# A change to a kernel

A Trainium2 kernel in raw Bass. Each change is traced through the code before it is run; then its result is given, and at the end why.

## The inputs

From the reference program:

~~~python
kernel_name = 'mk_flamingo_gated_d1_seqx_r4_f274e8'
~~~

The reference program's inputs, by name, type and shape:

~~~text
x: float32 [4, 512, 256]
ctx_1024: float32 [4, 512, 256]
g_xattn: float32 [1]
g_ffn: float32 [1]
L0_xattn_igate_kernel: float32 [768, 4]
L0_xattn_igate_bias: float32 [4]
L0_xattn_fgate_kernel: float32 [768, 4]
L0_xattn_fgate_bias: float32 [4]
L0_xattn_outnorm_scale: float32 [256]
L0_ffn_gate_w: float32 [9, 256]
L0_ffn_dyn_gate_w: float32 [8, 128, 256]
L0_ffn_dyn_up_w: float32 [8, 128, 256]
L0_ffn_dyn_down_w: float32 [8, 256, 128]
L0_ffn_sh_gate_w: float32 [1, 512, 256]
L0_ffn_sh_up_w: float32 [1, 512, 256]
L0_ffn_sh_down_w: float32 [1, 256, 512]
~~~

## The kernel

This version passes the check below. Parts that the changes do not touch are left out, as marked.

~~~python
import concourse.bass as bass
from concourse import mybir
from contextlib import ExitStack
def gated_mlstm_moe_block(nc, A, out):
    fp32, f32r, bf16, i32 = (mybir.dt.float32, mybir.dt.float32r, mybir.dt.bfloat16, mybir.dt.int32)
    ALU = mybir.AluOpType
    ACT = mybir.ActivationFunctionType
    AX = mybir.AxisListType
    P = 128
    B, SEQ, HD = 4, 512, 256
    NH, DH = 4, 64
    DA = DH + 1
    NC = SEQ // P
    NT = B * NC
    T = B * SEQ
    KH = HD // P
    E, EI = 8, 128
    SI = 512
    IC = SI // P
    CAP = 320
    EJ = 3
    EROWS = [128, 128, 64]
# ... lines 23 to 28 stand in the diff
    with ctx:
        def sb(name, shape, dt=fp32):
            return ctx.enter_context(nc.sbuf_tensor(name, shape, dt))
        def sem(name):
            return ctx.enter_context(nc.semaphore(name))
        def bank(name):
            return ctx.enter_context(nc.psum_tensor(name, [P, 512], fp32))
        def order(h):
            return (h % 2) * 2 + h // 2
        def bc(ap, axis, n):
            ap = ap.unsqueeze(axis)
            shape = list(ap.shape)
            shape[axis] = n
            return ap.to_broadcast(shape)
        xs = sb("xs", [P, NT, HD])
        v_aug = sb("v_aug", [P, NT, NH, DA])
        kT = sb("kT", [P, KH, T])
        qT = sb("qT", [P, KH, T])
        x2T = sb("x2T", [P, KH, T])
        normed = sb("normed", [P, 2, NC, HD])
        wgu_sh = sb("wgu_sh", [P, 2, KH, SI])
        wd_sh = sb("wd_sh", [P, IC, HD])
        wgu_dyn = sb("wgu_dyn", [P, 2, E, KH, EI])
# ... lines 52 to 58 stand in the diff
        out_scale = sb("out_scale", [P, HD])
        ident = sb("ident", [P, P])
# ... lines 61 to 64 left out
        iota1 = sb("iota1", [P, P], bf16)
# ... lines 66 to 76 left out
        m_half = sb("m_half", [P, 16])
# ... lines 78 to 86 stand in the diff
        dr = sb("dr", [P, NC, NH, P], f32r)
        u_t = sb("u_t", [P, NC, B, NH])
        w_t = sb("w_t", [P, NC, B, NH])
        n_t = sb("n_t", [P, NC, B, NH])
# ... lines 91 to 100 stand in the diff
        st_s = sb("st_s", [P, 16])
# ... lines 102 to 104 left out
        mean = sb("mean", [P, 16])
        var_eps = sb("var_eps", [P, 16])
        rstd = sb("rstd", [P, 16])
        den = sb("den", [P, 16])
# ... lines 109 to 114 stand in the diff
        lsh = sb("lsh", [P, NC, E])
# ... lines 116 to 123 left out
        before = sb("before", [P, NC, E])
# ... lines 125 to 135 left out
        t9 = sb("t9", [P, NC, E + 1])
        e9 = sb("e9", [P, NC, E + 1])
# ... lines 138 to 140 left out
        pk = sb("pk", [P, NC * E])
        onehot = sb("onehot", [P, NC * E, P], bf16)
        val = sb("val", [P, NT * E, NV], bf16)
# ... lines 144 to 146 left out
        slot_w = sb("slot_w", [P, E * EJ])
# ... lines 148 to 154 stand in the diff
        xg = k_flat[:, 0:n_xg].rearrange("p (r j h) -> p r j h", r=XR, j=EJ)
        xgT = k_flat[:, n_xg:n_xg + 2 * KH * CAP].rearrange("p (r k s) -> p r k s", r=2, k=KH)
        ys = q_flat[:, 0:n_ys].rearrange("p (r j h) -> p r j h", r=YR, j=EJ)
        act_d = q_flat[:, n_ys:n_ys + 2 * CAP].rearrange("p (r s) -> p r s", r=2)
# ... lines 159 to 177 stand in the diff
        small_in = sem("small_in")
# ... lines 179 to 185 left out
        gate_w_ready = sem("gate_w_ready")
# ... lines 187 to 194 stand in the diff
        cols_psum, cols_ready = sem("cols_psum"), sem("cols_ready")
        d_psum, dexp_ready = sem("d_psum"), sem("dexp_ready")
        scores_psum = sem("scores_psum")
        c_ready, far_ready, near_psum = sem("c_ready"), sem("far_ready"), sem("near_psum")
# ... lines 199 to 212 stand in the diff
        slots_ready = sem("slots_ready")
# ... lines 214 to 220 left out
        @block.sync
# ... lines 222 to 235 stand in the diff
                    sp.dma_start(out_v[b - 1], xs[:, (b - 1) * NC:b * NC, :]).then_inc(o_stored[b - 1], 16)
            sp.wait_ge(o_ready, NC * B)
            sp.dma_start(out_v[B - 1], xs[:, (B - 1) * NC:B * NC, :]).then_inc(o_stored[B - 1], 16)
            for b in range(B):
                sp.wait_ge(x2_stored[b], 16)
                sp.wait_ge(o_stored[b], 16)
            sp.wait_ge(added, 16 * E * EJ)
        @block.gpsimd
        def _(pool):
            done = [0]
            def step(ins):
                done[0] += 1
                ins.then_inc(pool_step, 1)
                pool.wait_ge(pool_step, done[0])
# ... lines 250 to 265 left out
            pool.affine_select(out=tri_b[:, :], in_=tri_b[:, :], compare_op=ALU.is_ge, fill=0.0, base=0,
                               pattern=[[1, P]], channel_multiplier=-1)
            pool.affine_select(out=causal_b[:, :, :], in_=causal_b[:, :, :], compare_op=ALU.is_ge, fill=NEG, base=0,
                               pattern=[[0, NH], [1, P]], channel_multiplier=-1)
            pool.affine_select(out=tri_e[:, :, :], in_=tri_e[:, :, :], compare_op=ALU.is_gt, fill=0.0, base=0,
# ... lines 271 to 280 stand in the diff
                pool.tensor_tensor(rstd[:, 0:m], var_eps[:, 0:m], m_half[:, 0:m], ALU.pow).then_inc(signal, 1)
# ... lines 282 to 287 left out
            def add_x(b):
                pool.wait_ge(z_ready, b + 1)
                if b == 0:
                    pool.wait_ge(tanh_ready, 1)
                z = heads[:, b % 2, :, :, 0:DH]
# ... lines 293 to 310 stand in the diff
            def gather(e):
                if e >= XR:
                    pool.wait_ge(xgT_psum, e - XR + 1)
                for j in range(EJ):
                    pool.indirect_dma_start(
                        out=xg[0:EROWS[j], e % XR, j, :], out_offset=None, in_=x2_dram[:, :],
                        in_offset=bass.IndirectOffsetOnAxis(ap=slot_g[0:EROWS[j], e * EJ + j:e * EJ + j + 1], axis=0),
                        bounds_check=T - 1, oob_is_err=False).then_inc(gathered[e % XR], 16)
# ... lines 319 to 340 left out
        def _(act):
            done = [0]
            def step(ins):
                done[0] += 1
# ... lines 345 to 360 stand in the diff
            act.activation(n_row[:, :], mld[:, :], ACT.Exp, scale=-1.0)
# ... lines 362 to 368 left out
            act.wait_ge(small_in, 16 * 5)
            act.activation(tanh_g[:, :], g_pair[:, :], ACT.Tanh).then_inc(tanh_ready, 1)
            def decay(n):
                act.wait_ge(d_psum, n + 1)
# ... lines 373 to 378 stand in the diff
                    act.copy(x2T[:, k, b * SEQ:(b + 1) * SEQ], t_ps[:, :]).then_inc(x2T_ready, 1)
            def copy_route(b):
                act.wait_ge(route_psum, b + 1)
                if b >= 2:
# ... lines 383 to 411 stand in the diff
                    act.wait_ge(du_psum, e - 1)
                act.copy(xgT[:, e % 2, 0, :], s0_ps[:, 0:CAP])
                act.copy(xgT[:, e % 2, 1, :], d_ps[:, 0:CAP]).then_inc(xgT_ready, 1)
# ... lines 415 to 423 left out
            for e in range(E + 1):
                if e < E:
# ... lines 426 to 429 left out
                    act.activation(sig[:, e % 2, 0:CAP], g_ps[:, 0:CAP], ACT.Tanh, scale=0.5).then_inc(dsig_ready, 1)
                if e >= 1:
                    weigh(e - 1)
# ... lines 433 to 439 stand in the diff
                        pe.wait_ge(qT_act if k == 0 else qT_dve, b)
                    for c in range(NC):
# ... lines 442 to 464 stand in the diff
                    pe.transpose(dst[:, c * P:(c + 1) * P], row[:, c * P:(c + 1) * P], ident[:, :])
            pe.wait_ge(decsel_ready, 1)
            pe.matmul(y_ps[:, 0:B * 2 * NC], par_sel[:, :], dec_sel[:, :, :, :].rearrange("p b a c -> p (b a c)"),
# ... lines 468 to 474 stand in the diff
                tok = slice(n * P, (n + 1) * P)
# ... lines 476 to 484 left out
                for h in range(NH):
                    g = slice(DH * (h % 2), DH * (h % 2) + DH)
                    i = h // 2
                    last = pe.matmul(qk_ps[h % 2][:, i * P:(i + 1) * P], kT[g, i, tok], qT[g, i, tok],
# ... lines 489 to 498 stand in the diff
                    pe.wait_ge(c_ready, n + 1)
                    pe.wait_ge(state_ready, n + 1)
# ... lines 501 to 505 left out
                if n + 1 < NT:
                    pe.wait_ge(uv_ready, n + 2)
                    for h in range(NH):
                        g = slice(DH * (h % 2), DH * (h % 2) + DH)
                        last = pe.matmul(kv_ps[g, h // 2, :], v_aug[:, n + 1, h, 0:DH], uv[:, (n + 1) % 2, h, :],
# ... lines 511 to 517 stand in the diff
                    if k >= 1:
                        pe.wait_ge(x2T_ready, KH * b + k)
                    for c in range(NC):
                        last = pe.transpose(t_ps[:, c * P:(c + 1) * P], normed[:, b % 2, c, k * P:(k + 1) * P],
                                            ident[:, :])
                    last.then_inc(x2T_psum, 1)
# ... lines 524 to 531 left out
            def count(b):
# ... lines 533 to 539 left out
# ... lines 540 to 545 stand in the diff
                        m = c * E + e
                        last = pe.matmul(slots_ps[:, e * EJ * NV:(e + 1) * EJ * NV], onehot[:, m, :],
                                         val_j[:, m, :, :].rearrange("p j v -> p (j v)"),
# ... lines 549 to 567 stand in the diff
                    last = pe.matmul(y_ps[:, 0:HD], act_sh[:, b % 2, i, c * P:(c + 1) * P], wd_sh[:, i, :],
                                     start=(i == 0), stop=(i == IC - 1))
                last.then_inc(y_psum, 1)
            for it in range(B + 3):
                for j in range(NC):
# ... lines 573 to 592 stand in the diff
# ... lines 593 to 627 left out
        def _(dve):
            done = [0]
            def step(ins):
                done[0] += 1
                ins.then_inc(dve_step, 1)
                dve.wait_ge(dve_step, done[0])
            def variance(m, width, eps, ready):
# ... lines 635 to 639 left out
# ... lines 640 to 645 stand in the diff
                    last = dve.bn_stats(st[:, c, :], xs[:, b * NC + c, :])
# ... lines 647 to 650 left out
                if b >= 2:
                    dve.wait_ge(qT_psum, KH * (b - 1))
                for c in range(NC):
# ... lines 654 to 663 stand in the diff
# ... lines 664 to 672 left out
# ... lines 673 to 698 stand in the diff
            dve.tensor_tensor(mld[:, :], cs[:, :], m_row[:, :], ALU.add)
            dve.tensor_scalar(negm[:, :], m_row[:, :], -1.0, None, ALU.mult).then_inc(mrow_ready, 1)
# ... lines 701 to 730 left out
            def decay_scores(n):
# ... lines 732 to 736 left out
                for a in range(2):
                    m = slice(a * 2 * P, (a + 1) * 2 * P)
                    last = dve.scalar_tensor_tensor(out=cmat[:, n % 2, m], in0=qk_ps[a], scalar=QSCALE,
# ... lines 740 to 748 stand in the diff
            def new_state(n):
                b, c = divmod(n, NC)
                dve.wait_ge(near_psum, n + 1)
# ... lines 752 to 764 stand in the diff
# ... lines 765 to 773 left out
            def head_stats(b):
# ... lines 775 to 788 left out
# ... lines 789 to 801 stand in the diff
                    last = dve.bn_stats(st[:, c, :], xs[:, b * NC + c, :])
                step(last)
                variance(NC, HD, 1e-5, None)
# ... lines 805 to 816 stand in the diff
# ... lines 817 to 819 left out
                dve.tensor_tensor(lsh[:, :, :], lg, bc(lmax[:, :], 2, E), ALU.subtract).then_inc(lsh_ready, 1)
# ... lines 821 to 862 left out
            def capacity(b):
                dve.wait_ge(csum_psum, b + 1)
                dve.tensor_copy(pos[:, :, :], csum_ps).then_inc(csum_read, 1)
                dve.wait_ge(csum_read, b + 1)
                step(dve.tensor_scalar(l9[:, :, 0:E], pos[:, :, :], float(CAP), None, ALU.is_le))
                step(dve.tensor_tensor(keep9[:, :, 0:E], l9[:, :, 0:E], valid[:, :, :], ALU.mult))
                step(dve.tensor_scalar(l9[:, :, :], keep9[:, :, :], -NEG, NEG, ALU.mult, ALU.add))
# ... lines 870 to 875 stand in the diff
                step(dve.scalar_tensor_tensor(out=tile_j[:, :], in0=pf, scalar=float(2 * P), in1=tile_j[:, :],
# ... lines 877 to 884 stand in the diff
                dve.tensor_reduce(rsum[:, :], e9[:, :, :], AX.X, ALU.add)
                step(dve.tensor_reduce(sdyn[:, :], e9[:, :, 0:E], AX.X, ALU.add))
                step(dve.reciprocal(rsum[:, :], rsum[:, :]))
                step(dve.tensor_scalar(rsum[:, :], rsum[:, :], half_gf[:, :], None, ALU.mult))
                dve.tensor_tensor(w_shared[:, b * NC:(b + 1) * NC], e9[:, :, E], rsum[:, :], ALU.mult)
                step(dve.tensor_tensor(sdyn[:, :], sdyn[:, :], rsum[:, :], ALU.mult))
                step(dve.tensor_tensor(rw[:, :, :], rw[:, :, :], bc(sdyn[:, :], 2, E), ALU.mult))
                step(dve.tensor_tensor(rw[:, :, :], rw[:, :, :], kf, ALU.mult))
                rf = rw[:, :, :].rearrange("p c e -> p (c e)")
                vb = val[:, b * NC * E:(b + 1) * NC * E, :]
                if b >= 1:
                    dve.wait_ge(slots_psum, b)
                step(dve.tensor_copy(vb[:, :, 2], rf))
                step(dve.tensor_tensor(res[:, :], rf, vb[:, :, 2], ALU.subtract))
                step(dve.tensor_copy(vb[:, :, 3], res[:, :]))
                step(dve.tensor_tensor(res[:, :], res[:, :], vb[:, :, 3], ALU.subtract))
# ... lines 901 to 924 stand in the diff
                dve.scalar_tensor_tensor(out=xs[:, n, :], in0=y_ps[:, 0:HD], scalar=w_shared[:, n:n + 1],
                                         in1=xs[:, n, :], op0=ALU.mult, op1=ALU.add).then_inc(o_ready, 1)
# ... lines 927 to 955 stand in the diff
# ... lines 956 to 972 left out
def kernel(**inputs):
# ... lines 974 to 976 left out
    a = {k: np.asarray(v) for k, v in inputs.items()}
# ... lines 978 to 1006 stand in the diff
~~~

## The check

Each version is built for the chip and then run in the instruction-level simulator with its race detector on. The run must end, and the outputs must be finite and agree with the reference within bounds. A version can fail by a data race, a semaphore race, a deadlock, NaN or inf, wrong values, a read of memory that it has not written, or a refusal by the build. The simulator fills memory that was never written with NaN and refuses most reads of bytes that still belong to an earlier tile.

## Change 1, to the kernel above

~~~diff
--- before.py
+++ after.py
@@ -23,6 +23,8 @@
     NV = 5
     XR, YR = 3, 2
     EMPTY = 4096.0
+    HS = SEQ // 2
+    NG = IC * 2
     QSCALE = float(DH) ** -0.5
     NEG = -1.0e30
     ctx = ExitStack()
@@ -52,7 +54,8 @@
         wd_dyn = sb("wd_dyn", [P, E, HD])
         w_route = sb("w_route", [P, KH, E + 1])
         w_gates = sb("w_gates", [P, 3 * KH, 2 * NH])
-        b_gates = sb("b_gates", [P, 2 * NH])
+        b_rows = sb("b_rows", [P, 2])
+        w_rows = sb("w_rows", [P, 2 * KH, 2, 8, NH])
         g_pair = sb("g_pair", [P, 2])
         tanh_g = sb("tanh_g", [P, 2])
         half_gf = sb("half_gf", [P, 1])
@@ -78,9 +81,9 @@
         act_sh = sb("act_sh", [P, 2, IC, SEQ])
         fmin, fabs, fexp, u_row, w_row, n_row, av, av_lo = (act_sh[:, i // IC, i % IC, :] for i in range(2 * IC))
         ones_row, av_hi = fexp, fabs.bitcast(f32r)
-        a_row = sb("a_row", [P, SEQ])
+        sig = sb("sig", [P, 2, SEQ])
+        a_row, negm = sig[:, 0, :], sig[:, 1, :]
         m_row = sb("m_row", [P, SEQ])
-        negm = sb("negm", [P, SEQ])
         dec_row = sb("dec_row", [P, NC])
         dec_sel = sb("dec_sel", [P, B, 2, NC])
         dl = sb("dl", [P, SEQ], f32r)
@@ -91,10 +94,10 @@
         dec_t = sb("dec_t", [P, B, 2, NC])
         dexp = sb("dexp", [P, 2, NH * P])
         cmat = sb("cmat", [P, 2, NH * P])
-        gate_tok = dexp[:, :, :].rearrange("p q (c r) -> p q c r", c=NC)
+        gi_row, gf_row = dexp[:, 0, :], dexp[:, 1, :]
         cs, mld = cmat[:, 0, :], cmat[:, 1, :]
         uv = sb("uv", [P, 2, NH, DA])
-        state = sb("state", [P, 2, 2, DA])
+        state = sb("state", [P, 2, 2, 2 * DA])
         far = sb("far", [P, 2, NH, DA])
         heads = sb("heads", [P, 2, NC, NH, DA])
         st = sb("st", [P, 16, 6])
@@ -109,6 +112,9 @@
         rden = sb("rden", [P, 16])
         rden2 = sb("rden2", [P, 16])
         hscale = sb("hscale", [P, 16])
+        hshift = sb("hshift", [P, 16])
+        scale2 = sb("scale2", [P, NC])
+        shift2 = sb("shift2", [P, NC])
         logit = sb("logit", [P, 2, NC, E + 1])
         lmax = sb("lmax", [P, NC])
         labs = sb("labs", [P, NC, E])
@@ -148,7 +154,6 @@
         slot_id = sb("slot_id", [P, E * EJ])
         slot_s = sb("slot_s", [P, E * EJ], i32)
         slot_g = sb("slot_g", [P, E * EJ], i32)
-        sig = sb("sig", [P, 2, SEQ])
         k_flat = kT[:, :, :].rearrange("p k t -> p (k t)")
         q_flat = qT[:, :, :].rearrange("p k t -> p (k t)")
         n_xg, n_ys = XR * EJ * HD, YR * EJ * HD
@@ -159,19 +164,21 @@
         s0_ps, s1_ps, d_ps, h_ps, t_ps, g_ps, u_ps, y_ps = (
             bank(s) for s in ("s0_ps", "s1_ps", "d_ps", "h_ps", "t_ps", "g_ps", "u_ps", "y_ps"))
         qk_ps = [s_[:, 0:2 * P] for s_ in (s0_ps, s1_ps)]
-        far_ps = [s_[:, 2 * P:2 * P + 2 * DA].rearrange("p (i d) -> p i d", i=2) for s_ in (s0_ps, s1_ps)]
+        far_ps = [s_[:, 2 * P:2 * P + 2 * DA] for s_ in (s0_ps, s1_ps)]
         kv_ps = h_ps[:, NH * DA:NH * DA + 2 * DA].rearrange("p (a d) -> p a d", a=2)
+        gate_ps = [g_ps, u_ps, y_ps, h_ps]
+        gu_ps = [g_ps, u_ps]
         near_ps = h_ps[:, 0:NH * DA].rearrange("p (h d) -> p h d", h=NH)
         route_ps = t_ps[:, 0:NC * (E + 1)].rearrange("p (c e) -> p c e", c=NC)
         csum_ps = t_ps[:, 64:64 + NC * E].rearrange("p (c e) -> p c e", c=NC)
         slots_ps = t_ps[:, 128:128 + E * EJ * NV]
         x2_dram = nc.dram_tensor("x2_rows", (T, HD), fp32, kind="Internal").ap()
-        x_v = A["x"].rearrange("(b c p) h -> b p c h", c=NC, p=P)
-        v_v = A["ctx"].rearrange("(n p) (h d) -> n p h d", p=P, h=NH)
+        x_v = A["x"].rearrange("p (b c) h -> b p c h", c=NC)
+        v_v = A["ctx"].rearrange("p (b c) (h d) -> b p (c h) d", c=NC, h=NH)
         kT_v = A["ctxT"].rearrange("(k p) (b s) -> b p k s", p=P, s=SEQ)
-        x2_v = x2_dram.rearrange("(b c p) h -> b p c h", c=NC, p=P)
-        out_v = out.rearrange("b (c p) h -> b p c h", p=P)
-        out_rows = out.rearrange("b s h -> (b s) h")
+        x2_v = x2_dram.rearrange("(p b c) h -> b p c h", c=NC, b=B)
+        out_v = out.rearrange("p (b c) h -> b p c h", c=NC)
+        out_rows = out.rearrange("p n h -> (p n) h")
         x_in = [sem(f"x_in{b}") for b in range(B)]
         k_in = sem("k_in")
         v_in = sem("v_in")
@@ -187,8 +194,8 @@
         var1_ready, rstd1_ready = sem("var1_ready"), sem("rstd1_ready")
         q_ready = sem("q_ready")
         qT_psum, qT_act, qT_dve = sem("qT_psum"), sem("qT_act"), sem("qT_dve")
-        gates_psum, gates_tok, gates_rows = sem("gates_psum"), sem("gates_tok"), sem("gates_rows")
-        fabs_ready, softplus_ready = sem("fabs_ready"), sem("softplus_ready")
+        gates_psum, gf_ready, gi_ready = sem("gates_psum"), sem("gf_ready"), sem("gi_ready")
+        softplus_ready = sem("softplus_ready")
         mrow_ready, exps_ready = sem("mrow_ready"), sem("exps_ready")
         drows_ready = sem("drows_ready")
         decsel_ready = sem("decsel_ready")
@@ -199,14 +206,16 @@
         uv_ready, state_ready, heads_ready = sem("uv_ready"), sem("state_ready"), sem("heads_ready")
         hvar_ready, hrstd_ready, z_ready, x1_ready = (
             sem("hvar_ready"), sem("hrstd_ready"), sem("z_ready"), sem("x1_ready"))
+        hscale_ready, scale2_ready = sem("hscale_ready"), sem("scale2_ready")
         var2_ready, rstd2_ready, x2_ready = sem("var2_ready"), sem("rstd2_ready"), sem("x2_ready")
         x2T_psum, x2T_ready = sem("x2T_psum"), sem("x2T_ready")
         route_psum, route_read = sem("route_psum"), sem("route_read")
         lsh_ready, ex_ready = sem("lsh_ready"), sem("ex_ready")
         valid_ready, csum_psum, csum_read = sem("valid_ready"), sem("csum_psum"), sem("csum_read")
         t9_ready, e9_ready = sem("t9_ready"), sem("e9_ready")
+        pk_ready, val_ready = sem("pk_ready"), sem("val_ready")
         onehot_ready, slots_psum, slots_read = sem("onehot_ready"), sem("slots_psum"), sem("slots_read")
-        g_psum, u_psum, sig_ready, act_ready = sem("g_psum"), sem("u_psum"), sem("sig_ready"), sem("act_ready")
+        gu_psum, sig_ready, act_ready = sem("gu_psum"), sem("sig_ready"), sem("act_ready")
         y_psum, o_ready = sem("y_psum"), sem("o_ready")
         x2_stored = [sem(f"x2_stored{b}") for b in range(B)]
         o_stored = [sem(f"o_stored{b}") for b in range(B)]
@@ -222,14 +231,16 @@
         def _(sp):
             for b in range(B):
                 sp.dma_start(xs[:, b * NC:(b + 1) * NC, :], x_v[b]).then_inc(x_in[b], 16)
-            for b in range(B):
                 sp.dma_start(kT[:, :, b * SEQ:(b + 1) * SEQ], kT_v[b]).then_inc(k_in, 16)
+            for b in range(B):
+                sp.dma_start(v_aug[:, b * NC:(b + 1) * NC, :, 0:DH].rearrange("p c h d -> p (c h) d"),
+                             v_v[b]).then_inc(v_in, 16)
             sp.dma_start(wgu_sh[:, :, :, :], A["wgu_sh"]).then_inc(w_sh_in, 16)
             sp.dma_start(wd_sh[:, :, :], A["wd_sh"]).then_inc(w_sh_in, 16)
             sp.dma_start(wgu_dyn[:, :, :, :, :], A["wgu_dyn"]).then_inc(w_dyn_in, 16)
             sp.dma_start(wd_dyn[:, :, :], A["wd_dyn"]).then_inc(w_dyn_in, 16)
             for b in range(B):
-                sp.wait_ge(x2_ready, NC * (b + 1))
+                sp.wait_ge(x2_ready, b + 1)
                 sp.dma_start(x2_v[b], normed[:, b % 2, :, :]).then_inc(x2_stored[b], 16)
                 if b >= 1:
                     sp.wait_ge(o_ready, NC * b)
@@ -271,10 +282,10 @@
                                pattern=[[1, E], [-1, E]], channel_multiplier=0)
             pool.iota(iota1[:, :], pattern=[[1, P]], base=1, channel_multiplier=0,
                       allow_small_or_imprecise_dtypes=True)
-            pool.iota(val[:, :, 0:1], pattern=[[0, NT * E], [0, 1]], base=0, channel_multiplier=1,
+            pool.iota(val[:, :, 0:1], pattern=[[0, NT * E], [0, 1]], base=-int(EMPTY), channel_multiplier=NT,
                       allow_small_or_imprecise_dtypes=True)
-            pool.iota(val[:, :, 1:2].rearrange("p (n e) v -> p n (e v)", e=E), pattern=[[P, NT], [0, E]],
-                      base=-int(EMPTY), channel_multiplier=0,
+            pool.iota(val[:, :, 1:2].rearrange("p (n e) v -> p n (e v)", e=E), pattern=[[1, NT], [0, E]],
+                      base=0, channel_multiplier=0,
                       allow_small_or_imprecise_dtypes=True).then_inc(consts_ready, 1)
             def rsqrt(m, ready, count, signal):
                 pool.wait_ge(ready, count)
@@ -293,18 +304,27 @@
                 xb = xs[:, b * NC:(b + 1) * NC, :].rearrange("p c (h d) -> p c h d", h=NH)
                 step(pool.tensor_tensor(z, z, bc(out_scale[:, :].rearrange("p (h d) -> p h d", h=NH), 1, NC), ALU.mult))
                 pool.tensor_tensor(xb, z, xb, ALU.add).then_inc(x1_ready, 1)
+            def one_hots(b):
+                pool.wait_ge(pk_ready, b + 1)
+                if b >= 1:
+                    pool.wait_ge(slots_psum, b)
+                for m in range(NC * E):
+                    last = pool.tensor_scalar(onehot[:, m, :], iota1[:, :], pk[:, m:m + 1], None, ALU.is_equal)
+                last.then_inc(onehot_ready, 1)
             for b in range(B):
                 rsqrt(NC, var1_ready, b + 1, rstd1_ready)
             pool.wait_ge(cols_ready, 1)
-            pool.wait_ge(v_in, 16 * NT)
+            pool.wait_ge(v_in, 16 * B)
             pool.wait_ge(ones_ready, 1)
-            for n in range(NT + NC):
+            for n in range(NT + 2 * NC):
                 if n < NT:
                     scaled_v(n)
-                if n >= NC and n % NC == 0:
+                if n >= 2 * NC and n % NC == 2:
+                    one_hots(n // NC - 2)
+                if NC <= n < NT + NC and n % NC == 0:
                     b = n // NC - 1
                     rsqrt(NC * NH, hvar_ready, b + 1, hrstd_ready)
-                if n >= NC and n % NC == 1:
+                if NC <= n < NT + NC and n % NC == 1:
                     b = n // NC - 1
                     add_x(b)
                     rsqrt(NC, var2_ready, b + 1, rstd2_ready)
@@ -345,16 +365,18 @@
                 ins.then_inc(act_step, 1)
                 act.wait_ge(act_step, done[0])
             act.dma_start(w_gates[:, :, :], A["w_gates"]).then_inc(small_in, 16)
-            act.dma_start(b_gates[:, :], A["b_gates"].partition_broadcast(P)).then_inc(small_in, 16)
+            act.dma_start(b_rows[:, :], A["b_rows"]).then_inc(small_in, 16)
             act.dma_start(g_pair[:, :], A["g_pair"].partition_broadcast(P)).then_inc(small_in, 16)
             act.dma_start(out_scale[:, :], A["out_scale"].partition_broadcast(P)).then_inc(small_in, 16)
             act.dma_start(w_route[:, :, :], A["w_route"]).then_inc(small_in, 16)
-            for n in range(NT):
-                act.dma_start(v_aug[:, n, :, 0:DH], v_v[n]).then_inc(v_in, 16)
             for b in range(B):
                 act.wait_ge(qT_psum, 2 * b + 1)
                 act.copy(qT[:, 0, b * SEQ:(b + 1) * SEQ], s0_ps[:, :]).then_inc(qT_act, 1)
-            act.wait_ge(fabs_ready, 1)
+            for b in range(B):
+                act.wait_ge(gates_psum, b + 1)
+                act.copy(gf_row[32 * b:32 * b + 32, :], gate_ps[b][32:64, :]).then_inc(gf_ready, 1)
+            act.wait_ge(gf_ready, B)
+            step(act.activation(fabs[:, :], gf_row[:, :], ACT.Abs, bias=b_rows[:, 1:2]))
             step(act.activation(fexp[:, :], fabs[:, :], ACT.Exp, scale=-1.0))
             act.activation(fabs[:, :], fexp[:, :], ACT.Ln, bias=1.0).then_inc(softplus_ready, 1)
             act.wait_ge(mrow_ready, 1)
@@ -373,6 +395,22 @@
                 if n >= 2:
                     act.wait_ge(c_ready, n - 1)
                 act.activation(dexp[:, n % 2, :], d_ps[:, :], ACT.Exp).then_inc(dexp_ready, 1)
+            def norm_heads(b):
+                hb = heads[:, b % 2, :, :, :].rearrange("p c h d -> p (c h) d")
+                act.wait_ge(hscale_ready, b + 1)
+                for g in range(NC * NH):
+                    last = act.activation(hb[:, g, 0:DH], hb[:, g, 0:DH], ACT.Identity, scale=hscale[:, g:g + 1],
+                                          bias=hshift[:, g:g + 1])
+                last.then_inc(z_ready, 1)
+            def norm_rows(b):
+                act.wait_ge(scale2_ready, b + 1)
+                if b >= 2:
+                    act.wait_ge(x2_stored[b - 2], 16)
+                    act.wait_ge(x2T_psum, KH * (b - 1))
+                for c in range(NC):
+                    last = act.activation(normed[:, b % 2, c, :], xs[:, b * NC + c, :], ACT.Identity,
+                                          scale=scale2[:, c:c + 1], bias=shift2[:, c:c + 1])
+                last.then_inc(x2_ready, 1)
             def copy_x2T(b):
                 for k in range(KH):
                     act.wait_ge(x2T_psum, KH * b + k + 1)
@@ -383,29 +421,34 @@
                     act.wait_ge(t9_ready, b - 1)
                 act.copy(logit[:, b % 2, :, :], route_ps).then_inc(route_read, 1)
             def gate_sigmoid(b, i):
-                m = IC * b + i
-                act.wait_ge(g_psum, m + 1)
+                m = NG * b + i
+                act.wait_ge(gu_psum, m + 1)
                 if m >= 2:
                     act.wait_ge(act_ready, m - 1)
-                act.activation(sig[:, m % 2, :], g_ps[:, :], ACT.Tanh, scale=0.5).then_inc(sig_ready, 1)
+                act.activation(sig[:, m % 2, 0:HS], gu_ps[m % 2][:, 0:HS], ACT.Tanh, scale=0.5).then_inc(sig_ready, 1)
             for it in range(B + 3):
                 for j in range(NC):
                     n = NC * it + j
+                    b = it - 2
                     if it < B:
                         decay(n)
+                    if 2 <= it <= B + 1:
+                        gate_sigmoid(b, 2 * j)
+                    if 1 <= it <= B and j == 0:
+                        norm_heads(it - 1)
                     if 1 <= it <= B and j == 2:
+                        norm_rows(it - 1)
+                    if 1 <= it <= B and j == 3:
                         copy_x2T(it - 1)
-                    if 1 <= it <= B and j == 3:
                         copy_route(it - 1)
                     if 2 <= it <= B + 1:
-                        b = it - 2
+                        if j == 1:
+                            act.wait_ge(t9_ready, b + 1)
+                            act.activation(e9[:, :, :], t9[:, :, :], ACT.Exp).then_inc(e9_ready, 1)
+                        gate_sigmoid(b, 2 * j + 1)
                         if j == 0:
                             act.wait_ge(lsh_ready, b + 1)
                             act.activation(ex[:, :, :], lsh[:, :, :], ACT.Exp).then_inc(ex_ready, 1)
-                        if j == 2:
-                            act.wait_ge(t9_ready, b + 1)
-                            act.activation(e9[:, :, :], t9[:, :, :], ACT.Exp).then_inc(e9_ready, 1)
-                        gate_sigmoid(b, j)
             def copy_xgT(e):
                 act.wait_ge(xgT_psum, e + 1)
                 if e >= 2:
@@ -433,7 +476,14 @@
         @block.tensor
         def _(pe):
             pe.wait_ge(consts_ready, 1)
-            for b in range(B):
+            pe.wait_ge(gate_w_ready, 1)
+            pe.wait_ge(k_in, 16 * B)
+            def gates_k(b):
+                for m in range(KH):
+                    pe.matmul(gate_ps[b][0:64, :], w_rows[:, KH + m, :, :, :].rearrange("p q j h -> p (q j h)"),
+                              kT[:, m, b * SEQ:(b + 1) * SEQ], start=(m == 0), stop=False)
+            for b in range(B):
+                gates_k(b)
                 pe.wait_ge(q_ready, b + 1)
                 for k, dst in ((0, s0_ps), (1, d_ps)):
                     if b >= 1:
@@ -442,23 +492,13 @@
                         last = pe.transpose(dst[:, c * P:(c + 1) * P], normed[:, b % 2, c, k * P:(k + 1) * P],
                                             ident[:, :])
                     last.then_inc(qT_psum, 1)
-            pe.wait_ge(gate_w_ready, 1)
-            pe.wait_ge(k_in, 16 * B)
             for b in range(B):
                 pe.wait_ge(qT_act, b + 1)
                 pe.wait_ge(qT_dve, b + 1)
-                for n in range(b * NC, (b + 1) * NC):
-                    s = slice(n * P, (n + 1) * P)
-                    for m in range(2 * KH):
-                        src = qT if m < KH else kT
-                        last = pe.matmul(t_ps[:, n * 2 * NH:(n + 1) * 2 * NH], src[:, m % KH, s], w_gates[:, m, :],
-                                         start=(m == 0), stop=(m == 2 * KH - 1))
-            last.then_inc(gates_psum, 1)
-            pe.wait_ge(gates_tok, 1)
-            for q, dst in ((1, u_ps), (0, g_ps)):
-                for c in range(NC):
-                    last = pe.transpose(dst[:, c * P:(c + 1) * P], gate_tok[:, q, c, :], ident[:, :])
-                last.then_inc(gates_rows, 1)
+                for m in range(KH):
+                    last = pe.matmul(gate_ps[b][0:64, :], w_rows[:, m, :, :, :].rearrange("p q j h -> p (q j h)"),
+                                     qT[:, m, b * SEQ:(b + 1) * SEQ], start=False, stop=(m == KH - 1))
+                last.then_inc(gates_psum, 1)
             pe.wait_ge(exps_ready, 1)
             for row, dst, c0 in ((u_row, s0_ps, 0), (w_row, d_ps, 1), (n_row, h_ps, 0)):
                 for c in range(c0, NC):
@@ -468,7 +508,7 @@
                       start=True, stop=True).then_inc(cols_psum, 1)
             pe.wait_ge(drows_ready, 1)
             pe.wait_ge(cols_ready, 1)
-            pe.wait_ge(v_in, 16 * NT)
+            pe.wait_ge(v_in, 16 * B)
             pe.wait_ge(ones_ready, 1)
             def scores(n):
                 b, c = divmod(n, NC)
@@ -489,10 +529,8 @@
                                      start=True, stop=True)
                 if c > 0:
                     pe.wait_ge(state_ready, n)
-                    for h in range(NH):
-                        g = slice(DH * (h % 2), DH * (h % 2) + DH)
-                        last = pe.matmul(far_ps[h % 2][:, h // 2, :], qT[g, h // 2, tok],
-                                         state[g, (n - 1) % 2, h // 2, :], start=True, stop=True)
+                    for i in range(2):
+                        last = pe.matmul(far_ps[i], qT[:, i, tok], state[:, (n - 1) % 2, i, :], start=True, stop=True)
                 last.then_inc(scores_psum, 1)
             def near(n):
                 if n >= 0:
@@ -511,7 +549,7 @@
                                          start=True, stop=True)
                 last.then_inc(near_psum, 1)
             def transpose_x2(b):
-                pe.wait_ge(x2_ready, NC * (b + 1))
+                pe.wait_ge(x2_ready, b + 1)
                 if b >= 1:
                     pe.wait_ge(csum_read, b)
                 for k in range(KH):
@@ -540,6 +578,7 @@
                 pe.matmul(csum_ps, tri_b[:, :], valid_b[:, :, :], start=False, stop=True).then_inc(csum_psum, 1)
             def list_slots(b):
                 pe.wait_ge(onehot_ready, b + 1)
+                pe.wait_ge(val_ready, EJ * (b + 1))
                 pe.wait_ge(route_read, min(b + 2, B))
                 for e in range(E):
                     for c in range(NC):
@@ -549,19 +588,19 @@
                                          start=(c == 0), stop=(c == NC - 1))
                 last.then_inc(slots_psum, 1)
             def gate_up(b, i):
-                m = IC * b + i
-                s = slice(b * SEQ, (b + 1) * SEQ)
+                m = NG * b + i
+                s = slice(b * SEQ + (i % 2) * HS, b * SEQ + (i % 2 + 1) * HS)
                 if m == 0:
                     pe.wait_ge(w_sh_in, 32)
-                for w, dst, signal in ((0, g_ps, g_psum), (1, u_ps, u_psum)):
-                    if m >= 1:
-                        pe.wait_ge(act_ready, m)
+                if m >= 2:
+                    pe.wait_ge(act_ready, m - 1)
+                for w in range(2):
                     for k in range(KH):
-                        last = pe.matmul(dst[:, :], wgu_sh[:, w, k, i * P:(i + 1) * P], x2T[:, k, s],
-                                         start=(k == 0), stop=(k == KH - 1))
-                    last.then_inc(signal, 1)
+                        last = pe.matmul(gu_ps[m % 2][:, w * HS:(w + 1) * HS], wgu_sh[:, w, k, (i // 2) * P:(i // 2 + 1) * P],
+                                         x2T[:, k, s], start=(k == 0), stop=(k == KH - 1))
+                last.then_inc(gu_psum, 1)
             def down(b, c):
-                pe.wait_ge(act_ready, IC * (b + 1))
+                pe.wait_ge(act_ready, NG * (b + 1))
                 if b * NC + c >= 1:
                     pe.wait_ge(o_ready, b * NC + c)
                 for i in range(IC):
@@ -573,20 +612,22 @@
                     n = NC * it + j
                     if it < B:
                         scores(n)
+                    if 2 <= it <= B + 1:
+                        gate_up(it - 2, 2 * j)
                     if n <= NT:
                         near(n - 1)
+                    if 1 <= it <= B and j == 3:
+                        transpose_x2(it - 1)
                     if 2 <= it <= B + 1:
+                        gate_up(it - 2, 2 * j + 1)
                         if j == 1:
                             count(it - 2)
-                        gate_up(it - 2, j)
-                    if 1 <= it <= B and j == 2:
-                        transpose_x2(it - 1)
+                    if 3 <= it <= B + 2:
+                        down(it - 3, j)
                     if 1 <= it <= B and j == 3:
                         route(it - 1)
                     if 2 <= it <= B + 1 and j == 3:
                         list_slots(it - 2)
-                    if 3 <= it <= B + 2:
-                        down(it - 3, j)
             def spread(e):
                 pe.wait_ge(gathered[e % XR], 16 * EJ * (e // XR + 1))
                 if e >= 1:
@@ -640,6 +681,14 @@
                 step(dve.scalar_tensor_tensor(out=st_d2[:, 0:m], in0=st_d[:, 0:m], scalar=0.25, in1=st_d[:, 0:m],
                                               op0=ALU.mult, op1=ALU.mult))
             dve.memset(v_aug[:, :, :, DH:DA].rearrange("p n h d -> p (n h d)"), 1.0).then_inc(ones_ready, 1)
+            dve.memset(state[:, :, :, :].rearrange("p r i d -> p (r i d)"), 0.0)
+            dve.wait_ge(small_in, 16 * 5)
+            for m in range(KH):
+                for q in range(2):
+                    wq, wk, wv = (bc(w_gates[:, m + KH * i, q * NH:(q + 1) * NH], 1, 8) for i in range(3))
+                    dve.tensor_copy(w_rows[:, m, q, :, :], wq)
+                    last = dve.tensor_tensor(w_rows[:, KH + m, q, :, :], wk, wv, ALU.add)
+            last.then_inc(gate_w_ready, 1)
             for b in range(B):
                 dve.wait_ge(x_in[b], 16)
                 for c in range(NC):
@@ -654,10 +703,6 @@
                     last = dve.tensor_scalar(normed[:, b % 2, c, :], xs[:, b * NC + c, :], mean[:, c:c + 1],
                                              rstd[:, c:c + 1], ALU.subtract, ALU.mult)
                 last.then_inc(q_ready, 1)
-                if b == 0:
-                    dve.wait_ge(small_in, 16 * 5)
-                    dve.tensor_tensor(w_gates[:, KH:2 * KH, :], w_gates[:, KH:2 * KH, :], w_gates[:, 2 * KH:3 * KH, :],
-                                      ALU.add).then_inc(gate_w_ready, 1)
                 dve.wait_ge(qT_psum, KH * b + 2)
                 dve.tensor_copy(qT[:, 1, b * SEQ:(b + 1) * SEQ], d_ps[:, :]).then_inc(qT_dve, 1)
             dve.wait_ge(consts_ready, 1)
@@ -673,26 +718,17 @@
             step(dve.tensor_tensor(parity[:, :], head_of[:, 0:2], head_of[:, 2:4], ALU.add))
             for a in range(2):
                 dve.tensor_copy(par_sel[:, a * DH:(a + 1) * DH], parity[:, a:a + 1].to_broadcast([P, DH]))
-            dve.wait_ge(gates_psum, 1)
-            gp = t_ps[:, 0:NT * 2 * NH].rearrange("p (b c q h) -> p c q b h", c=NC, q=2, h=NH)
-            for c in range(NC):
-                for q in range(2):
-                    last = dve.tensor_tensor(
-                        gate_tok[:, q, c, :].rearrange("p (b j h) -> p b j h", j=8, h=NH),
-                        bc(gp[:, c, q, :, :], 2, 8),
-                        bc(bc(b_gates[:, q * NH:(q + 1) * NH], 1, 8), 1, B), ALU.add)
-            last.then_inc(gates_tok, 1)
-            dve.wait_ge(gates_rows, 1)
-            dve.tensor_scalar(fmin[:, :], u_ps[:, :], 0.0, None, ALU.min)
-            step(dve.tensor_copy(w_row[:, :], u_ps[:, :]))
-            dve.scalar_tensor_tensor(out=fabs[:, :], in0=w_row[:, :], scalar=-1.0, in1=w_row[:, :],
-                                     op0=ALU.mult, op1=ALU.max).then_inc(fabs_ready, 1)
+            for b in range(B):
+                dve.wait_ge(gf_ready, b + 1)
+                dve.tensor_copy(gi_row[32 * b:32 * b + 32, :], gate_ps[b][0:32, :]).then_inc(gi_ready, 1)
+            dve.wait_ge(gi_ready, B)
+            step(dve.tensor_scalar(fmin[:, :], gf_row[:, :], b_rows[:, 1:2], 0.0, ALU.add, ALU.min))
             dve.wait_ge(softplus_ready, 1)
             dve.memset(ones_row[:, :], 1.0)
             step(dve.tensor_tensor(fmin[:, :], fmin[:, :], fabs[:, :], ALU.subtract))
             step(dve.tensor_tensor_scan(cs[:, :], ones_row[:, :], fmin[:, :], 0.0, ALU.mult, ALU.add))
-            dve.wait_ge(gates_rows, 2)
-            step(dve.tensor_tensor(a_row[:, :], g_ps[:, :], cs[:, :], ALU.subtract))
+            step(dve.scalar_tensor_tensor(out=a_row[:, :], in0=gi_row[:, :], scalar=b_rows[:, 0:1], in1=cs[:, :],
+                                          op0=ALU.add, op1=ALU.subtract))
             step(dve.tensor_tensor_scan(m_row[:, :], ones_row[:, :], a_row[:, :], -3.0e38, ALU.mult, ALU.max))
             dve.tensor_tensor(dec_row[:, 1:NC], m_row[:, P - 1:(NC - 1) * P:P], m_row[:, 2 * P - 1:NC * P:P],
                               ALU.subtract)
@@ -740,9 +776,10 @@
                                                     in1=dexp[:, n % 2, m], op0=ALU.mult, op1=ALU.mult)
                 last.then_inc(c_ready, 1)
                 if c > 0:
-                    for a in range(2):
-                        last = dve.tensor_tensor(far[:, n % 2, a:NH:2, :], far_ps[a], bc(w_t[:, c, b, a:NH:2], 2, DA),
-                                                 ALU.mult)
+                    for i in range(2):
+                        last = dve.tensor_tensor(far[:, n % 2, 2 * i:2 * i + 2, :],
+                                                 far_ps[i].rearrange("p (h d) -> p h d", h=2),
+                                                 bc(w_t[:, c, b, 2 * i:2 * i + 2], 2, DA), ALU.mult)
                     last.then_inc(far_ready, 1)
                 else:
                     dve.memset(far[:, n % 2, :, :], 0.0).then_inc(far_ready, 1)
@@ -752,13 +789,18 @@
                 if n >= 2:
                     dve.wait_ge(scores_psum, n)
                 if c == 0 or c == NC - 1:
-                    dve.tensor_copy(state[:, n % 2, :, :], kv_ps).then_inc(state_ready, 1)
+                    for a in range(2):
+                        g, d = slice(DH * a, DH * a + DH), slice(DA * a, DA * a + DA)
+                        last = dve.tensor_copy(state[g, n % 2, :, d], kv_ps[g, :, :])
+                    last.then_inc(state_ready, 1)
                 else:
                     dve.wait_ge(state_ready, n)
-                    for a in range(2):
-                        last = dve.scalar_tensor_tensor(
-                            out=state[:, n % 2, a, :], in0=state[:, (n - 1) % 2, a, :], scalar=dec_t[:, b, a, c:c + 1],
-                            in1=kv_ps[:, a, :], op0=ALU.mult, op1=ALU.add)
+                    for i in range(2):
+                        for a in range(2):
+                            g, d = slice(DH * a, DH * a + DH), slice(DA * a, DA * a + DA)
+                            last = dve.scalar_tensor_tensor(
+                                out=state[g, n % 2, i, d], in0=state[g, (n - 1) % 2, i, d],
+                                scalar=dec_t[g, b, i, c:c + 1], in1=kv_ps[g, i, :], op0=ALU.mult, op1=ALU.add)
                     last.then_inc(state_ready, 1)
             def join(n):
                 b, c = divmod(n, NC)
@@ -789,13 +831,12 @@
                 step(dve.tensor_tensor(st_v[:, :], st_v[:, :], rden2[:, :], ALU.mult))
                 dve.tensor_scalar(var_eps[:, :], st_v[:, :], 1e-6, None, ALU.add).then_inc(hvar_ready, 1)
             def head_norm(b):
-                hb = heads[:, b % 2, :, :, :].rearrange("p c h d -> p (c h) d")
                 dve.wait_ge(hrstd_ready, b + 1)
+                if b >= 1:
+                    dve.wait_ge(z_ready, b)
                 step(dve.tensor_tensor(hscale[:, :], rstd[:, :], rden[:, :], ALU.mult))
-                for g in range(NC * NH):
-                    last = dve.tensor_scalar(hb[:, g, 0:DH], hb[:, g, 0:DH],
-                                             mean[:, g:g + 1], hscale[:, g:g + 1], ALU.subtract, ALU.mult)
-                last.then_inc(z_ready, 1)
+                dve.scalar_tensor_tensor(out=hshift[:, :], in0=mean[:, :], scalar=-1.0, in1=hscale[:, :],
+                                         op0=ALU.mult, op1=ALU.mult).then_inc(hscale_ready, 1)
             def norm2_stats(b):
                 dve.wait_ge(x1_ready, b + 1)
                 for c in range(NC):
@@ -805,12 +846,11 @@
                 dve.tensor_tensor(var_eps[:, 0:NC], st_v[:, 0:NC], st_d2[:, 0:NC], ALU.add).then_inc(var2_ready, 1)
             def norm2(b):
                 dve.wait_ge(rstd2_ready, b + 1)
-                if b >= 2:
-                    dve.wait_ge(x2_stored[b - 2], 16)
-                    dve.wait_ge(x2T_psum, KH * (b - 1))
-                for c in range(NC):
-                    dve.tensor_scalar(normed[:, b % 2, c, :], xs[:, b * NC + c, :], mean[:, c:c + 1],
-                                      rstd[:, c:c + 1], ALU.subtract, ALU.mult).then_inc(x2_ready, 1)
+                if b >= 1:
+                    dve.wait_ge(x2_ready, b)
+                dve.tensor_copy(scale2[:, :], rstd[:, 0:NC])
+                dve.scalar_tensor_tensor(out=shift2[:, :], in0=mean[:, 0:NC], scalar=-1.0, in1=rstd[:, 0:NC],
+                                         op0=ALU.mult, op1=ALU.mult).then_inc(scale2_ready, 1)
             def choose(b):
                 lg = logit[:, b % 2, :, 0:E]
                 pq = "p (c i) j -> p c i j"
@@ -870,6 +910,8 @@
                 step(dve.tensor_tensor(l9[:, :, :], l9[:, :, :], logit[:, b % 2, :, :], ALU.add))
                 step(dve.tensor_reduce(lmax[:, :], l9[:, :, :], AX.X, ALU.max))
                 dve.tensor_tensor(t9[:, :, :], l9[:, :, :], bc(lmax[:, :], 2, E + 1), ALU.subtract).then_inc(t9_ready, 1)
+                if b >= 1:
+                    dve.wait_ge(onehot_ready, b)
                 kf = keep9[:, :, 0:E]
                 pf = pos[:, :, :].rearrange("p c e -> p (c e)")
                 step(dve.tensor_scalar(tile_j[:, :], pf, float(P), None, ALU.is_gt))
@@ -877,8 +919,8 @@
                                               op0=ALU.is_gt, op1=ALU.add))
                 step(dve.scalar_tensor_tensor(out=pk[:, :], in0=tile_j[:, :], scalar=-float(P), in1=pf,
                                               op0=ALU.mult, op1=ALU.add))
-                step(dve.tensor_tensor(pk[:, :].rearrange("p (c e) -> p c e", c=NC),
-                                       pk[:, :].rearrange("p (c e) -> p c e", c=NC), kf, ALU.mult))
+                dve.tensor_tensor(pk[:, :].rearrange("p (c e) -> p c e", c=NC),
+                                  pk[:, :].rearrange("p (c e) -> p c e", c=NC), kf, ALU.mult).then_inc(pk_ready, 1)
             def weights(b):
                 kf = keep9[:, :, 0:E]
                 dve.wait_ge(e9_ready, b + 1)
@@ -901,24 +943,22 @@
                 step(dve.tensor_copy(vb[:, :, 4], res[:, :]))
                 for j in range(EJ):
                     dve.scalar_tensor_tensor(out=val_j[:, :, j, :], in0=bc(tile_j[:, :], 2, NV), scalar=float(j),
-                                             in1=vb, op0=ALU.is_equal, op1=ALU.mult)
-                for m in range(NC * E):
-                    last = dve.tensor_scalar(onehot[:, m, :], iota1[:, :], pk[:, m:m + 1], None, ALU.is_equal)
-                last.then_inc(onehot_ready, 1)
+                                             in1=vb, op0=ALU.is_equal,
+                                             op1=ALU.mult).then_inc(val_ready, 1)
             def add_slots(b):
                 dve.wait_ge(slots_psum, b + 1)
                 sf = slots[:, :, :, :].rearrange("p e j v -> p (e j v)")
                 dve.tensor_tensor(sf, sf, slots_ps, ALU.add).then_inc(slots_read, 1)
                 dve.wait_ge(slots_read, b + 1)
             def silu_mul(b, i):
-                m = IC * b + i
+                m = NG * b + i
                 dve.wait_ge(sig_ready, m + 1)
                 if b >= 2 and i == 0:
                     dve.wait_ge(y_psum, NC * (b - 1))
-                step(dve.scalar_tensor_tensor(out=sig[:, m % 2, :], in0=sig[:, m % 2, :], scalar=1.0, in1=g_ps[:, :],
-                                              op0=ALU.add, op1=ALU.mult))
-                dve.wait_ge(u_psum, m + 1)
-                dve.tensor_tensor(act_sh[:, b % 2, i, :], sig[:, m % 2, :], u_ps[:, :], ALU.mult).then_inc(act_ready, 1)
+                step(dve.scalar_tensor_tensor(out=sig[:, m % 2, 0:HS], in0=sig[:, m % 2, 0:HS], scalar=1.0,
+                                              in1=gu_ps[m % 2][:, 0:HS], op0=ALU.add, op1=ALU.mult))
+                dve.tensor_tensor(act_sh[:, b % 2, i // 2, (i % 2) * HS:(i % 2 + 1) * HS], sig[:, m % 2, 0:HS],
+                                  gu_ps[m % 2][:, HS:2 * HS], ALU.mult).then_inc(act_ready, 1)
             def shared_out(b, c):
                 n = b * NC + c
                 dve.wait_ge(y_psum, n + 1)
@@ -927,29 +967,31 @@
             for it in range(B + 3):
                 for j in range(NC):
                     n = NC * it + j
+                    b = it - 2
                     if it < B:
                         decay_scores(n)
                     if 1 <= n <= NT:
                         join(n - 1)
                     if it < B:
                         new_state(n)
+                    if 2 <= it <= B + 1:
+                        silu_mul(b, 2 * j)
                     if 1 <= it <= B:
                         if j == 0:
                             head_stats(it - 1)
                             head_norm(it - 1)
-                        if j == 1:
+                        if j == 2:
                             norm2_stats(it - 1)
                             norm2(it - 1)
                     if 2 <= it <= B + 1:
                         if j == 0:
-                            choose(it - 2)
+                            choose(b)
                         if j == 1:
-                            capacity(it - 2)
-                        if j == 2:
-                            weights(it - 2)
-                        silu_mul(it - 2, j)
+                            capacity(b)
+                            weights(b)
+                        silu_mul(b, 2 * j + 1)
                         if j == 3:
-                            add_slots(it - 2)
+                            add_slots(b)
                     if 3 <= it <= B + 2:
                         shared_out(it - 3, j)
                     if it == B + 1 and j == 3:
@@ -978,29 +1020,29 @@
     P, KH = 128, 2
     def lay(t):
         return np.ascontiguousarray(t)
-    x = a["x"].reshape(2048, 256)
-    ctx = a["ctx_1024"].reshape(2048, 256)
+    x = a["x"].reshape(16, P, 256).transpose(1, 0, 2)
+    ctx = a["ctx_1024"].reshape(16, P, 256).transpose(1, 0, 2)
     sh = np.stack([a["L0_ffn_sh_gate_w"][0], a["L0_ffn_sh_up_w"][0]])
     dyn = np.stack([a["L0_ffn_dyn_gate_w"], a["L0_ffn_dyn_up_w"]])
     gates = np.concatenate([a["L0_xattn_igate_kernel"], a["L0_xattn_fgate_kernel"]], axis=1)
     laid = {
         "x": lay(x),
         "ctx": lay(ctx),
-        "ctxT": lay(ctx.T),
+        "ctxT": lay(a["ctx_1024"].reshape(2048, 256).T),
         "wgu_sh": lay(sh.reshape(2, 512, KH, P).transpose(3, 0, 2, 1)),
         "wd_sh": lay(a["L0_ffn_sh_down_w"][0].reshape(256, 4, P).transpose(2, 1, 0)),
         "wgu_dyn": lay(dyn.reshape(2, 8, P, KH, P).transpose(4, 0, 1, 3, 2)),
         "wd_dyn": lay(a["L0_ffn_dyn_down_w"].transpose(2, 0, 1)),
         "w_route": lay(a["L0_ffn_gate_w"].reshape(9, KH, P).transpose(2, 1, 0)),
         "w_gates": lay(gates.reshape(3 * KH, P, 8).transpose(1, 0, 2)),
-        "b_gates": lay(np.concatenate([a["L0_xattn_igate_bias"], a["L0_xattn_fgate_bias"]])),
+        "b_rows": lay(np.tile(np.stack([a["L0_xattn_igate_bias"], a["L0_xattn_fgate_bias"]], axis=1), (32, 1))),
         "g_pair": lay(np.concatenate([a["g_xattn"], a["g_ffn"]])),
         "out_scale": lay(a["L0_xattn_outnorm_scale"]),
     }
     nc = bacc.Bacc("TRN2", target_bir_lowering=False, num_devices=1)
     fp32 = mybir.dt.float32
     aps = {k: nc.dram_tensor(f"in_{k}", v.shape, fp32, kind="ExternalInput").ap() for k, v in laid.items()}
-    out = nc.dram_tensor("out_rows", (4, 512, 256), fp32, kind="ExternalOutput").ap()
+    out = nc.dram_tensor("out_rows", (P, 16, 256), fp32, kind="ExternalOutput").ap()
     gated_mlstm_moe_block(nc, aps, out)
     r = run(nc, [{f"in_{k}": v for k, v in laid.items()}], core_ids=[0])
-    return r.results[0]["out_rows"]
+    return r.results[0]["out_rows"].transpose(1, 0, 2).reshape(4, 512, 256)
~~~

### Trace

1. The diff, hunk by hunk.
- Constants HS = 256 and NG = 8.
- `b_gates` becomes `b_rows`; `w_rows` is new; `a_row` and `negm` now alias `sig`; `gi_row` and `gf_row` alias `dexp`; `state` widens to [P,2,2,130]; `hshift`, `scale2` and `shift2` are new.
- `far_ps` is indexed by head pair; `gate_ps` and `gu_ps` are bank lists; the x, ctx, x2 and out views become partition-major.
- Semaphores: `gf_ready`, `gi_ready`, `hscale_ready`, `scale2_ready`, `pk_ready`, `val_ready` and `gu_psum` are new; `x2_ready` now counts once per batch.
- SP takes over the `v_in` loads. Pool gets new iota bases, `one_hots` and a longer loop.
- ACT gets the forget-gate copies, `norm_heads`, `norm_rows` and half-width tanh. PE gets row-form gates, full-K far matmuls, half-width `gate_up` and a new order.
- DVE builds `w_rows`, zeroes `state`, splits the state updates, moves the norm2 calls from j == 1 to j == 2, and moves `weights` to j == 1. The host layouts follow.

2. Gates. The `w_rows` columns are (q j h), 2*8*4 = 64, so `gate_ps[b][0:64, :]` holds the input gate in rows 0:32 and the forget gate in rows 32:64. Rows 32b + 4j + h match `b_rows`, a 4-row pattern tiled 32 times. Do the K and Q halves accumulate correctly? `gates_k(b)` starts with `start=(m == 0)`, and the Q half uses `start=False` in the same bank. The transposes between go to `s0_ps` and `d_ps`, other banks, so no written-bits are cleared.

3. Could ACT and DVE collide on a gate bank? For b=0, ACT copies after `gates_psum` 1 and raises `gf_ready` to 1. DVE reads that bank only after `dve.wait_ge(gf_ready, b + 1)`, while ACT moves on to `gate_ps[1]`. The last trip, b=3, is `h_ps` with `gf_ready` 4. Closed. ACT reads `b_rows` after `gf_ready` B, which descends from `gate_w_ready` and DVE's `small_in` wait of 80, the total of five DMAs.

4. State. Head h = 2i + a sits in partitions 64a and columns 65a of pair i. `state[g, n % 2, i, d]` takes `kv_ps[g, i, :]`, and off-diagonal blocks keep the memset zero. The far matmul for i yields heads 2i and 2i+1, which DVE writes to `far[:, n % 2, 2 * i:2 * i + 2, :]`. `dec_t[g, b, i, c:c + 1]` keeps the old index h//2. The DVE operands all start at 0 or at 64, one quadrant per instruction. Correct.

5. Row ids. `val` columns 0 and 1 give 16p - 4096 and n. 16p - 4096 is a multiple of 16 with quotient -256 to -129, exact in bf16. `x2_v` with "(p b c)" and `out_rows` with "(p n)" both address 16p + n. Consistent.

6. One-hots. Pool reaches `one_hots` at n = 10, 14, 18, 22, for b = 0..3. `pk` rewriting waits `onehot_ready` >= b, and `onehot` rewriting waits `slots_psum` >= b. `val_ready` reaches 3(b+1). These pairings hold.

7. Norm handoff at the first batch, it=1, j=0, n=4. Pool runs `scaled_v(4)`, then waits `hvar_ready` 1. DVE must pass `new_state(4)`, which waits `near_psum` 5. PE calls near(-1), near(0), ..., so `near_psum` 5 comes from near(3), which waits `uv_ready` n + 2 = 5 and reads uv of chunk 4. Pool has issued that chunk already. DVE then does `head_stats(0)`, Pool answers with `hrstd_ready`, and ACT's `norm_heads(0)` gets `hscale_ready` 1. No cycle at n=4, but the margin is zero chunks.

8. Next Pool trip, n=5. It runs `scaled_v(5)`, then `add_x(0)`, then `rsqrt(NC, var2_ready, b + 1, rstd2_ready)`, which does `pool.wait_ge(ready, count)` with `var2_ready` >= 1. Who raises it? Only `norm2_stats(0)` on DVE. Its call stood under `if j == 1:` (n=5) and now stands under `if j == 2:`, that is n=6, after `decay_scores(6)`, `join(5)` and `new_state(6)`.

9. Can DVE pass `new_state(6)` while Pool sits in that wait? It holds `dve.wait_ge(near_psum, n + 1)`, here 7. The seventh increment is near(5), issued by PE at n=6. near(5) has n + 1 = 6 < NT, so PE first does `pe.wait_ge(uv_ready, n + 2)`, here 7, and then multiplies with `uv[:, (n + 1) % 2, h, :]` for chunk 6.

10. Where does `uv_ready` 7 come from? The body of `scaled_v` is left out. The printed loop calls it once per n, and PE needs at most 16 counts for 16 chunks, so the seventh count is `scaled_v(6)`. That call belongs to Pool's n=6 trip, behind the blocked `rsqrt` of n=5. The Trainium skill's architecture page gives each engine its own instruction stream, synchronised through semaphores; Pool's stream has the wait ahead of `scaled_v(6)`.

11. The cycle is: Pool waits `var2_ready` 1 from DVE; DVE waits `near_psum` 7 from PE; PE waits `uv_ready` 7 from Pool. Could another line break it? Pool's hunk keeps `n % NC == 1` for `add_x` and this `rsqrt`. In the old order, `norm2_stats(0)` at n=5 needed `new_state(5)`, near(4) and `uv_ready` 6, which `scaled_v(5)` supplied. The one-trip move crosses that margin.

12. Remaining places. `gate_up` alternates two banks and waits `act_ready` >= m - 1 before reuse; DVE reads both halves before that increment. `scale2` reuse waits `x2_ready` >= b; `hscale` reuse waits `z_ready` >= b. `sig` is first written by tanh at it=2, long after the `a_row` and `negm` work. No earlier fault appears in the prologue or in n = 0..5.

13. Weighing. The gate prologue and state layout hold. The three-engine cycle at n=5/6 involves no timing choice and is met on every schedule, before any shared-expert work starts. The forecast is a hang with Pool at `var2_ready`, DVE at `near_psum` and PE at `uv_ready`. The one reservation is the unprinted body of `scaled_v`.

Verdict before the run: it deadlocks (chance of passing: 5 in 100).

### Result

The version deadlocked.

~~~text
DeadlockException: Deadlock detected!
simulate(): machine quiescent with 56 timeline(s) still parked — deadlock:
  core 0 I-1140: parked on SemWait { wait: SyncWait { sync_type: semaphore, id: 139, ant_name: Some("uv_ready"), wait_mode: sem_ge_imm, wait_value: Some(7), wait_reg: None }, receive_overhead_ns: 29 }
  core 0 I-152: parked on SemWait { wait: SyncWait { sync_type: semaphore, id: 148, ant_name: Some("var2_ready"), wait_mode: sem_ge_imm, wait_value: Some(1), wait_reg: None }, receive_overhead_ns: 35 }
[cut]
~~~

## Trying a fix

Step 11 found this cycle: I-1140 parked on `uv_ready` 7 is its PE wait and I-152 on `var2_ready` 1 its Pool wait; the rest is cut. Pool must issue `scaled_v(6)` before that wait. Moving `rsqrt` to `n % NC == 2` keeps the new DVE order.

~~~diff
--- before.py
+++ after.py
@@ -328,4 +328,6 @@
                     b = n // NC - 1
                     add_x(b)
+                if NC <= n < NT + NC and n % NC == 2:
+                    b = n // NC - 1
                     rsqrt(NC, var2_ready, b + 1, rstd2_ready)
             def gather(e):
~~~

Pool now runs `scaled_v(6)` before it waits for `var2_ready`, so near(5) and `new_state(6)` can finish and `norm2_stats(0)` follows. From n=10 `one_hots` stands ahead of the wait, but its `pk_ready` comes from DVE's trip before. The margin is still zero chunks. The main risk is a later fault that the hang hid, such as a count or a use of `negm` in left-out lines; a pass remains likelier. Chance of passing: 76 in 100.

The patched version passed the check.

The pass confirms that the cycle is gone and that the left-out lines raise no further fault under this check; the patched version was not run on a chip. The patch cures the fault and keeps the whole change. It gives up an earlier place: from n=10 to n=18 the `rsqrt` stands behind `one_hots`. Moving the DVE calls back to `if j == 1:` is another place (not run), but undoes a line of the change.

## Why change 1 failed

The rule is that an engine must not wait ahead of its own work on which the awaited signal depends. It comes from the code's waits and, in the Trainium skill's architecture page, one instruction stream per engine joined by semaphores. In the old kernel `norm2_stats(0)` at n = 5 followed `new_state(5)`, whose chain ended in `scaled_v(5)`, already issued. A chip would hang in the failing version too (not run).

The trace in hindsight. The forecast was right, and steps 8 to 11 decided it. DVE's wait on `near_psum` is not in the printed part of the message, so DVE's exact parking place is only likely; `join(5)`, whose body is left out, comes before `new_state(6)`.



Step 10 inferred the hidden `scaled_v` increment; the parked PE wait fits it. The patched version's pass supports steps 2, 5, 6 and 12 under the check only.

To carry over. When a change moves a signal later or a wait earlier, as between trips of a software-pipelined loop, find each engine that waits for the signal. Check that the waiting engine issues, ahead of that wait, all of its own work on which the signal depends.
